# A change to a kernel

A Trainium2 kernel in raw Bass. Each change is traced through the code before it is run; then its result is given, and at the end why.

## The inputs

From the reference program:

~~~python
kernel_name = 'mk_metaformer_d2_conv_nchw128_r2_36a2cf'
~~~

The reference program's inputs, by name, type and shape:

~~~text
x: float32 [4, 64, 128, 128]
L0_conv_s_ll: float32 [64]
L0_conv_s_lh: float32 [64]
L0_conv_s_hl: float32 [64]
L0_conv_s_hh: float32 [64]
L0_conv_w1: float32 [64, 256]
L0_conv_b1: float32 [64]
L0_conv_w2: float32 [256, 64]
L0_conv_b2: float32 [256]
L0_ffn_gate_w: float32 [32, 64]
L0_ffn_gate_b: float32 [32]
L0_ffn_weight1: float32 [32, 65, 256]
L0_ffn_weight2: float32 [32, 257, 64]
L1_conv_w_ud: float32 [64, 64, 9]
L1_conv_w_du: float32 [64, 64, 9]
L1_conv_w_lr: float32 [64, 64, 9]
L1_conv_w_rl: float32 [64, 64, 9]
L1_ffn_router_w: float32 [64, 8]
L1_ffn_router_b: float32 [8]
L1_ffn_expert_w: float32 [8, 64, 64]
L1_ffn_expert_b: float32 [8, 64]
~~~

## The kernel

This version passes the check below. Parts that the changes do not touch are left out, as marked.

~~~python
import numpy as np
import concourse.bass as bass
from concourse import mybir
from contextlib import ExitStack
F32 = mybir.dt.float32
F32R = mybir.dt.float32r
BF16 = mybir.dt.bfloat16
U32 = mybir.dt.uint32
ACT = mybir.ActivationFunctionType
ALU = mybir.AluOpType
AXX = mybir.AxisListType.X
P = 128
B, C, H, W = 4, 64, 128, 128
HP, WP = H // 2, W // 2
JR = 4
N = JR * W
NG = HP // JR
CHUNKS = NG * B
SLOT = B * HP * WP
TOK = HP * W
E0, HID, K0 = 32, 256, 8
XBUFS = 10
E1 = 8
TAPS = 9
ND = 5
PAD = 8
SENTINEL = 2.0
EPS_C, EPS_T = 1e-6, 1e-5
def back(k, u, steps, unroll):
    return k + (u - steps) // unroll, (u - steps) % unroll
def valid(k, u, unroll, total):
    return not isinstance(k, int) or 0 <= k * unroll + u < total
def wait(engine, sem, count):
    if not isinstance(count, int) or count > 0:
        engine.wait_ge(sem, count)
def settle(engine, sem):
    engine.sem_inc(sem, 1)
def pipelined(engine, step, total, unroll, lag, tail=0, head=1):
# ... lines 39 to 49 left out
class Chain:
    def __init__(self, engine, sem, base=0, count=0):
        self.engine, self.sem, self.base, self.count = engine, sem, base, count
    def __call__(self, instruction):
        self.count += 1
        instruction.then_inc(self.sem, 1)
        self.engine.wait_ge(self.sem, self.base + self.count)
# ... lines 57 to 61 left out
class Mem:
    def __init__(self, nc, ctx, phase):
        self.nc, self.ctx, self.phase = nc, ctx, phase
    def sb(self, name, shape, dt=F32):
        return self.ctx.enter_context(self.nc.sbuf_tensor(f"{self.phase}_{name}", shape, dt))
    def ps(self, name, shape=(P, 512), dt=F32):
        return self.ctx.enter_context(self.nc.psum_tensor(f"{self.phase}_{name}", list(shape), dt))
    def sem(self, name):
        return self.ctx.enter_context(self.nc.semaphore(f"{self.phase}_{name}"))
    def sems(self, name, n):
        return [self.sem(f"{name}{i}") for i in range(n)]
MIX_LOADS = 2 + 12 + 1 + 2
def load_mixture(sp, g, a):
    def load(dst, src):
        sp.dma_start(dst, src, allow_slow_non_contiguous=True).then_inc(g.mix_loaded, 16)
# ... lines 77 to 84 left out
        self.tensor, self.at = tensor, at
# ... lines 86 to 95 left out
def setup_block0(nc, g, a):
    with ExitStack() as ctx:
# ... lines 98 to 110 left out
        loaded, ident_ready, const_ready = m.sem("loaded"), m.sem("ident"), m.sem("const")
        turned, gate_blocks, gate_centred = m.sem("turned"), m.sem("gblk"), m.sem("gcen")
        rec_ready, rec_turned, exp_ready, chain, done = (
            m.sem("rec"), m.sem("recT"), m.sem("es"), m.sem("chain"), m.sem("done"))
# ... lines 115 to 117 left out
        with nc.Block() as block:
            @block.sync
            def _(sp):
                def load(dst, src):
                    sp.dma_start(dst, src, allow_slow_non_contiguous=True).then_inc(loaded, 16)
# ... lines 123 to 142 left out
            def _(dve):
# ... lines 144 to 155 left out
                dve.tensor_tensor(g.Cm[:], g.ident, g.J[:], ALU.subtract).then_inc(const_ready, 1)
# ... lines 157 to 162 left out
                dve.tensor_scalar(bcomb[:], bcast(tmp[:, 2:4, 0:C], 2, 2), 0.5, None, ALU.mult).then_inc(rec_ready, 1)
# ... lines 164 to 185 left out
            def _(act):
                act.wait_ge(loaded, 16 * NL)
                act.activation(es[:], s4[:], ACT.Exp).then_inc(exp_ready, 1)
# ... lines 189 to 203 left out
def wavelet_mixer(nc, g, a):
    AHEAD = 3
    LAG = 5
    PAIRS = CHUNKS // 2
    with ExitStack() as ctx:
        m = Mem(nc, ctx, "wm")
        xc = [m.ps("xc0"), m.ps("xc1")]
        va, rec, tc, tt, lg, tv = (m.ps(n) for n in ("va", "rec", "tc", "tt", "lg", "tv"))
        xin, x1_out, tok_out = m.sems("xin", XBUFS), m.sems("x1o", XBUFS), m.sems("tko", 4)
        s = {n: m.sem(n) for n in (
# ... lines 214 to 217 left out
        exact_ready = m.sem("exact")
        xh, xl = ([m.sb(f"{n}{i}", [P, N], F32R) for i in range(2)] for n in ("xh", "xl"))
        sq_hi, sq_lo, Jr, Cmr = m.sb("sqh", [P, N], F32R), m.sb("sql", [P, N], F32R), g.Jr, m.sb("Cmr", [P, P], F32R)
        xr, sq, rr, nn, lowS, tsq, ts, trs = g.xr, g.sq, g.rr, g.nn, g.lowS, g.tsq, g.ts, g.trs
# ... lines 222 to 226 left out
        def buf(c):
            return xr[c % XBUFS]
        with nc.Block() as block:
            @block.sync
            def _(sp):
                def load(c):
                    wait(sp, x1_out[c % XBUFS], c // XBUFS * 16)
                    wait(sp, s["tturned"], c - XBUFS + 1)
                    wait(sp, s["logits"], (c - XBUFS) // 2 * 2 + 2)
                    for t in range(2):
                        sp.dma_start(buf(c)[t * C:t * C + C].rearrange("p (j w) -> p j w", j=JR),
                                     x_src[c % B, t][:, c // B * JR:c // B * JR + JR, :]).then_inc(xin[c % XBUFS], 16)
# ... lines 239 to 245 left out
                def store_x1(c):
                    wait(sp, s["x1"], c + 1)
                    sp.dma_start(g.x1s[c:c + 1].rearrange("t p n -> p (t n)"), buf(c)).then_inc(x1_out[c % XBUFS], 16)
                def store_tokens(c):
                    wait(sp, s["tcopied"], c + 1)
                    sp.dma_start(tok_dst[c % B][:, c // B * JR:c // B * JR + JR, :],
                                 ts[c % 4].rearrange("p (j x) -> p j x", j=JR)).then_inc(tok_out[c % 4], 16)
                for c in range(AHEAD):
                    load(c)
                for sem in g.setup_sems:
                    sp.sem_clear(sem)
# ... lines 257 to 265 left out
                for u in range(XBUFS):
                    sp.wait_ge(x1_out[u], 16 * len(range(u, CHUNKS, XBUFS)))
                for u in range(4):
                    sp.wait_ge(tok_out[u], 16 * (CHUNKS // 4))
            @block.tensor
            def _(pe):
                pe.wait_ge(exact_ready, 1)
                def centre(c):
                    wait(pe, s["xparts"], c + 1)
                    wait(pe, s["normed"], c - 1)
                    pe.matmul(xc[c % 2][:], Cmr[:], xh[c % 2][:], start=True, stop=False)
                    pe.matmul(xc[c % 2][:], Cmr[:], xl[c % 2][:], start=False, stop=True).then_inc(s["centred"], 1)
                def variance(c):
                    wait(pe, s["parts"], c + 1)
                    wait(pe, s["lnv"], c)
                    pe.matmul(va[:], Jr[:], sq_hi[:], start=True, stop=False)
                    pe.matmul(va[:], Jr[:], sq_lo[:], start=False, stop=True).then_inc(s["var"], 1)
                def low(c):
                    wait(pe, s["normed"], c + 1)
# ... lines 285 to 296 left out
                def token_variance(pair, c):
                    wait(pe, s["tsquared"], 2 * pair + 2)
                    wait(pe, s["low_s"], min(c + 1, CHUNKS))
# ... lines 300 to 303 left out
                def token_centre(c):
                    wait(pe, s["x1"], c + 1)
                    wait(pe, s["tsquared"], c)
                    pe.matmul(tc[:], g.Cm[:], buf(c), start=True, stop=True).then_inc(s["tcentred"], 1)
# ... lines 308 to 335 left out
            def _(act):
                load_ln_exp(nc, act)
                def square(c):
                    wait(act, s["centred"], c + 1)
                    wait(act, s["parts"], c - 1)
                    act.activation(sq[c % 2], xc[c % 2][:], ACT.Square).then_inc(s["squared"], 1)
                def log_of_variance(c):
                    wait(act, s["var"], c + 1)
                    wait(act, s["normed"], c - 1)
                    act.activation(rr[c % 2], va[:], ACT.Ln, bias=g.eps[:, 0:1]).then_inc(s["lnv"], 1)
                def rstd(c):
                    act.wait_ge(s["lnv"], c + 1)
                    act.activation(rr[c % 2], rr[c % 2], ACT.Exp, scale=-0.5).then_inc(s["rstd"], 1)
                def copy_low(c):
                    wait(act, s["low"], c + 1)
                    wait(act, s["rec"], c - 1)
                    act.activation(lowS[c % 2], tv[:, 0:N // 2], ACT.Identity, bias=g.b1[:]).then_inc(s["low_s"], 1)
                def token_rstd(pair):
                    wait(act, s["tvar"], 2 * pair + 2)
                    wait(act, s["glog"], pair)
                    act.activation(trs, tv[:], ACT.Ln, bias=g.eps[:, 1:2]).then_inc(s["tln"], 1)
                    act.wait_ge(s["tln"], pair + 1)
                    act.activation(trs, trs, ACT.Exp, scale=-0.5).then_inc(s["trstd"], 1)
                def token_square(c):
                    wait(act, s["tcentred"], c + 1)
                    wait(act, s["tvar"], c - 1)
                    act.activation(tsq[c % 2], tc[:], ACT.Square).then_inc(s["tsquared"], 1)
# ... lines 363 to 376 left out
            def _(pool):
                def low_of_square(c):
                    wait(pool, s["high"], c + 1)
                    pool.tensor_tensor(sq_lo[:], sq[c % 2], sq_hi[:].bitcast(F32), ALU.subtract).then_inc(s["parts"], 1)
                def low_of_x(c):
                    wait(pool, s["xhigh"], c + 1)
                    wait(pool, s["centred"], c - 1)
# ... lines 384 to 393 left out
            def _(dve):
                dve.tensor_copy(Cmr[:], g.Cm[:]).then_inc(exact_ready, 1)
                def high_of_x(c):
                    wait(dve, xin[c % XBUFS], c // XBUFS * 32 + 32)
                    wait(dve, s["centred"], c - 1)
                    dve.tensor_copy(xh[c % 2][:], buf(c)).then_inc(s["xhigh"], 1)
# ... lines 400 to 406 left out
                def high_of_square(c):
                    wait(dve, s["squared"], c + 1)
                    wait(dve, s["var"], c)
                    dve.tensor_copy(sq_hi[:], sq[c % 2]).then_inc(s["high"], 1)
                def normalise(c):
                    wait(dve, s["rstd"], c + 1)
                    wait(dve, s["low"], c - 1)
                    dve.tensor_tensor(nn[c % 2], xc[c % 2][:], rr[c % 2], ALU.mult).then_inc(s["normed"], 1)
# ... lines 415 to 418 left out
                def scale_logits(pair):
# ... lines 420 to 422 left out
                    at = p * (TOK + PAD) + k * N
                    dve.tensor_tensor(g.E[:, at:at + N], lg[:], trs, ALU.mult).then_inc(s["glog"], 1)
# ... lines 425 to 439 left out
def expert_choice(nc, g, a):
    with ExitStack() as ctx:
# ... lines 442 to 455 left out
        mean, var, pooled = v.take(2, K0), v.take(2, K0), v.take(2, C)
# ... lines 457 to 459 left out
        rows = m.sb("rows", [P, 2, K0], U32)
        psw, pso, psp, psh, pst = (m.ps(n) for n in ("psw", "pso", "psp", "psh", "pst"))
        chain, swap_ready, swapped, biased, exped, packed, swapped2, rows_ready, gathered = (
            m.sem(n) for n in ("chain", "swr", "sw", "nb", "exp", "pk", "sw2", "rows", "gath"))
        indexed, vln, vexp, pooled_r, poolT, pT_r, hid_r, hT_r, out_r, oT_r, outT_r, done = (
            m.sem(n) for n in ("mi", "vln", "vexp", "pool", "poolT", "pT", "hid", "hT", "out", "oT", "outT", "dn"))
        pair_of = [g.E[:, 0:TOK], g.E[:, TOK + PAD:2 * TOK + PAD]]
        padded = [g.E[:, 0:TOK + PAD], g.E[:, TOK:2 * TOK + PAD]]
        data_of = [e2[0][:, 0:TOK], e2[1][:, PAD:TOK + PAD]]
        with nc.Block() as block:
            @block.sync
            def _(sp):
                for sem in g.scan_sems[1][4:6]:
                    sp.sem_clear(sem)
            @block.vector
            def _(dve):
                link = Chain(dve, chain)
                link(dve.memset(g.D[:], 0.0))
                for q in range(4):
                    part = slice(q * E0, q * E0 + E0)
                    dve.memset(hpc[part], float(P * (q % 2)))
                    for p in range(2):
                        dve.memset(base[part, p:p + 1], float((2 * p + q // 2) * 2 * TOK + q % 2))
# ... lines 483 to 485 left out
                for b2 in range(2):
                    dve.tensor_tensor(sel64[:, b2 * E0:b2 * E0 + E0],
                                      g.ident[:, 2 * b2 * E0:2 * b2 * E0 + E0],
                                      g.ident[:, (2 * b2 + 1) * E0:(2 * b2 + 2) * E0], ALU.add)
# ... lines 490 to 498 left out
                link(dve.tensor_scalar(nb, mg, g.gate_b[:], -1.0, ALU.add, ALU.mult))
                dve.tensor_scalar(nb, nb, g.gate_b[:], None, ALU.add).then_inc(biased, 1)
# ... lines 501 to 506 left out
                for p in range(2):
                    last = dve.tensor_scalar(rows[:, p], own[:, p, K0:2 * K0], 2.0, base[:, p:p + 1],
                                             ALU.mult, ALU.add)
                last.then_inc(rows_ready, 1)
                dve.wait_ge(exped, 4)
                link(dve.scalar_tensor_tensor(jf, jf, float(P), own[:, :, K0:2 * K0], ALU.mult, ALU.add))
                dve.tensor_scalar(own[:, :, K0:2 * K0], jf, hpc, None, ALU.add).then_inc(packed, 1)
# ... lines 514 to 521 left out
                link(dve.tensor_tensor(cmp1, cmp1, cmp2, ALU.mult))
                link(dve.tensor_tensor(cmp2, them[0], mine[0], ALU.is_gt))
                link(dve.tensor_tensor(cmp1, cmp1, cmp2, ALU.add))
                link(dve.tensor_reduce(cnt, cmp1, AXX, ALU.add))
                dve.tensor_tensor(zt, own[:, :, 16], oth[:, :, 16], ALU.add)
                link(dve.tensor_tensor(chosen, cnt, bcast(thr, 1, 2), ALU.is_lt))
                dve.reciprocal(rz, zt)
                dve.tensor_tensor(lst, chosen, own[:, :, 0:K0], ALU.mult)
                link(dve.tensor_scalar(lst2, chosen, -SENTINEL, SENTINEL, ALU.mult, ALU.add))
                dve.tensor_tensor(wgt, lst, bcast(rz, 2, K0), ALU.mult)
                link(dve.tensor_tensor(lst2, lst2, lst, ALU.add))
                link(dve.match_replace(out=e2[0], in_to_replace=lst2[:, 0], in_values=padded[0], imm_value=0.0))
                dve.wait_ge(gathered, 16 * 2 * K0)
                link(dve.tensor_reduce(mean, gath, AXX, ALU.add))
                link(dve.tensor_scalar(mean, mean, 1.0 / C, None, ALU.mult))
                link(dve.tensor_tensor(xcg, gath, bcast(mean, 3, C), ALU.subtract))
                link(dve.tensor_tensor(sqg, xcg, xcg, ALU.mult))
                link(dve.tensor_reduce(var, sqg, AXX, ALU.add))
                dve.tensor_scalar(var, var, 1.0 / C, None, ALU.mult).then_inc(vln, 1)
                dve.wait_ge(vexp, 2)
                link(dve.tensor_tensor(wgt, wgt, var, ALU.mult))
                link(dve.tensor_tensor(xcg, xcg, bcast(wgt, 3, C), ALU.mult))
                dve.tensor_reduce(pooled, xcg.rearrange("p a k c -> p a c k"), AXX, ALU.add
                                  ).then_inc(pooled_r, 1)
                dve.wait_ge(poolT, 1)
                dve.tensor_copy(pT[0:C], psp[0:C, 0:P]).then_inc(pT_r, 1)
                link(dve.match_replace(out=e2[1], in_to_replace=lst2[:, 1], in_values=padded[1], imm_value=0.0))
                for p in range(2):
                    dve.tensor_tensor(pair_of[p], pair_of[p], data_of[p], ALU.subtract).then_inc(done, 1)
                dve.wait_ge(out_r, 1)
                src = psp[0:C, 256:256 + E0 * B].rearrange("p (e a b) -> p a b e", e=E0, a=2)
                for h in range(2):
                    last = dve.tensor_copy(oT[0:C, :, :, h], src)
                last.then_inc(oT_r, 1)
                dve.wait_ge(outT_r, 1)
                for b in range(B):
# ... lines 558 to 564 stand in the diff
            @block.scalar
            def _(act):
                load_ln_exp(nc, act)
                act.wait_ge(biased, 1)
                for p in range(2):
                    act.activation(own[:, p, 0:K0], mx[:, p], ACT.Exp, bias=nb[:, p:p + 1]).then_inc(exped, 1)
                for p in range(2):
                    act.wait_ge(indexed, p + 1)
                    act.activation(pair_of[p], pair_of[p], ACT.Exp, bias=nb[:, p:p + 1],
                                   accum_out=own[:, p, 16:17]).then_inc(exped, 1)
                act.wait_ge(vln, 1)
                act.activation(var, var, ACT.Ln, bias=g.eps[:, 1:2]).then_inc(vexp, 1)
                act.wait_ge(vexp, 1)
                act.activation(var, var, ACT.Exp, scale=-0.5).then_inc(vexp, 1)
# ... lines 579 to 582 left out
            def _(pool):
                pool.wait_ge(rows_ready, 1)
                for p in range(2):
                    for i in range(K0):
                        pool.indirect_dma_start(
                            out=gath[:, p, i, :], out_offset=None,
                            in_=g.x1tok.rearrange("b j w (h c) -> (b j w h) c", h=2),
                            in_offset=bass.IndirectOffsetOnAxis(ap=rows[:, p, i:i + 1], axis=0),
                        ).then_inc(gathered, 16)
            @block.tensor
            def _(pe):
# ... lines 594 to 606 left out
                for e in range(E0):
                    for t in range(2):
                        at = (t * E0 + e) * B
                        last = pe.matmul(psh[:, at:at + B], g.W1[0:C + 1, e, t * P:t * P + P],
                                         pooled_of[:, e], start=True, stop=True)
                last.then_inc(hid_r, 1)
                pe.wait_ge(hT_r, 1)
                out = psp[0:C, 256:256 + E0 * B]
                pe.matmul(out, g.w2bias, sele[0:E0].rearrange("p e b -> p (e b)"),
                          start=True, stop=False, skip_group_check=True)
                for e in range(E0):
                    for t in range(2):
                        last = pe.matmul(out[:, e * B:e * B + B], g.W2[:, e, t, :], hT[:, t, e * B:e * B + B],
                                         start=False, stop=(e == E0 - 1 and t == 1), skip_group_check=True)
                last.then_inc(out_r, 1)
                pe.wait_ge(oT_r, 1)
                for p in range(2):
                    last = pe.transpose(pst[:, p * C:p * C + C], oT[0:C, p].rearrange("p b h e -> p (b h e)"),
# ... lines 625 to 638 stand in the diff
        s.update(zip(("hi", "full", "lo", "conv"), g.scan_sems[0][:4]))
        s.update(zip(("high", "parts"), g.setup_sems[0:2]))
        Xv = g.X[:].rearrange("p (s n) -> p s n", s=2)
        Xl = g.X[:].rearrange("p (s b j w) -> p s b j w", s=2, b=B, j=HP)
        early = [Xv[:, 1, (b + 1) * HP * WP - N:(b + 1) * HP * WP] for b in range(B)]
        late = [g.E[:, b * N:b * N + N] for b in range(B)]
        inner = slice(2, 2 + 64)
# ... lines 646 to 689 stand in the diff
                            pe.matmul(out, t[:, d * P:d * P + P], g.yh[:, :, d:d + 64],
                                      start=(t is g.Tlo[0] and d == 0), stop=False)
                    pe.wait_ge(s["lo"], n)
                    for d in range(ND):
# ... lines 694 to 798 stand in the diff
        v = Views(g.X, 0)
        wn = {i: v.take(2, C * TAPS, parts=C) if in_x else m.sb(f"wn{i}", [C, 2, C * TAPS]) for i in passes}
        wf = [v.take(TAPS, C) if in_x else m.sb(f"wf{i}", [P, TAPS, C]) for i in range(2)]
        ident = v.take(P) if in_x else m.sb("id", [P, P])
        loads = 16 * 2 * len(passes)
        psa, psb = ([m.ps(f"{n}{i}") for i in range(2)] for n in ("a", "b"))
        loaded, idr, turned, copied, chain, done, pads = g.weight_sems
        A8 = 8
        def blocks(t, pi):
            Tv = t.rearrange("p (d po c) -> p d po c", d=ND, po=2)
            rows = slice(pi * C, pi * C + C)
            if pi == 0:
                return [(Tv[rows, 0:5, 0, :], 0, 5), (Tv[rows, 1:5, 1, :], 1, 4)]
            return [(Tv[rows, 0:4, 0, :], 1, 4), (Tv[rows, 0:5, 1, :], 0, 5)]
        with nc.Block() as block:
# ... lines 814 to 839 left out
            def _(dve):
                link = Chain(dve, chain)
                dve.tensor_tensor(ident[:], g.Cm[:], g.J[:], ALU.add).then_inc(idr, 1)
                if not in_x:
                    dve.memset(g.rt[:], 0.0).then_inc(pads, 1)
                for t in (g.yh, g.yl):
                    dve.memset(t[:].bitcast(F32), 0.0).then_inc(pads, 1)
                for n, i in enumerate(passes):
# ... lines 848 to 856 left out
                    for pi in range(2):
                        his = blocks(g.Thi[i][:], pi)
                        for (dst, t0, taps), (hi, _, _) in zip(blocks(g.Tlo[i][:], pi), his):
                            last = dve.tensor_tensor(dst, wf[n % 2][pi * C:pi * C + C, t0:t0 + 2 * taps - 1:2, :],
                                                     hi.bitcast(F32), ALU.subtract)
# ... lines 862 to 864 left out
def scan_pass(nc, g, a, i):
    vertical, reverse, turn = i < 2, i % 2 == 1, i == 1
    with ExitStack() as ctx:
        m = Mem(nc, ctx, f"s{i}")
        ps = [m.ps(f"ps{r}") for r in range(2)]
        hi_ready, full_ready, lo_ready, conv_done, turned, staged = g.scan_sems[i % 2]
        Xv = g.X[:].rearrange("p (s b j w) -> p s b j w", s=2, b=B, j=HP)
        LINES = 128
        RING = 4
        xs = None if vertical else [m.sb(f"xs{r}", [P, B, 64]) for r in range(RING)]
        def line(j, slot):
            if vertical:
                return Xv[:, slot, :, bass.ds(j, 1), :].rearrange("p b j w -> p b (j w)")
            return Xv[:, slot, :, :, bass.ds(j, 1)].rearrange("p b j w -> p b (j w)")
        def place(n):
            k, r = divmod(n, 2)
            return (63 - k, 1 - r) if reverse else (k, r)
        inner = slice(2, 2 + 64)
        with nc.Block() as block:
            if i in (1, 2):
                @block.sync
                def _(sp):
                    for sem in g.scan_sems[1 - i % 2]:
                        sp.sem_clear(sem)
# ... lines 889 to 891 left out
            def _(pe):
                def step(k, r):
                    n = 2 * k + r
                    out = ps[r][:, 0:B * 64].rearrange("p (b w) -> p b w", b=B)
# ... lines 896 to 910 left out
            def _(dve):
# ... lines 912 to 916 left out
                def step(n):
# ... lines 918 to 922 left out
                    conv = ps[n % 2][:, 0:B * 64].rearrange("p (b w) -> p b w", b=B)
                    dve.scalar_tensor_tensor(g.yh[:, :, inner], conv, 0.0, x, ALU.max, ALU.add
                                             ).then_inc(hi_ready, 1)
                    full = x
                    if turn:
                        full = g.ybuf[slot][:]
# ... lines 929 to 954 left out
            else:
                @block.scalar
                def _(act):
                    stored = turned
                    def fetch(n):
                        wait(act, stored, n - RING)
                        act.activation(xs[n % RING][:], line(*place(n)), ACT.Copy).then_inc(staged, 1)
                    def store(n):
                        act.wait_ge(full_ready, n)
                        act.wait_ge(lo_ready, n + 1)
                        act.activation(line(*place(n)), xs[n % RING][:], ACT.Copy).then_inc(stored, 1)
# ... lines 966 to 971 left out
def top2_mixture(nc, g, a, y_out):
    G2 = 2 * E1
    BLOCKS = 6
    ROWS = BLOCKS * G2
    TILES = N // P
# ... lines 977 to 980 left out
    PAIRS = CHUNKS // 2
# ... lines 982 to 984 left out
    with ExitStack() as ctx:
        m = Mem(nc, ctx, "tm")
        rx = m.sb("rx", [P, TW])
        rev, bb = m.sb("rev", [P, E1]), m.sb("bb", [ROWS, 2, C])
        rbias, wexp, bn = g.rbias, g.wexp, g.bn
        bhi, bias = m.sb("bhi", [ROWS, 2 * C], F32R), m.sb("bias", [ROWS, 2 * C], F32R)
# ... lines 991 to 993 left out
        x2 = [[m.sb(f"x2_{u}{i}", [P, N]) for i in range(2)] for u in range(2)]
# ... lines 995 to 1009 left out
        x2_in, nd_in = ([[m.sem(f"{n}{u}{i}") for i in range(2)] for u in range(2)] for n in ("x2i", "nd"))
        y_st = m.sems("yst", 2)
        s = {n: m.sem(n) for n in (
# ... lines 1013 to 1015 left out
        chain, pool_chain, act_chain, chain0, prep_done = (
            m.sem(n) for n in ("chain", "pchain", "achain", "chain0", "prepd"))
        Xv = g.X[:].rearrange("p (s n) -> p s n", s=2)
        x_dst = y_out.rearrange("b c (j t) w -> b t c j w", t=2)
        wide = [P, GR, E1]
        def xview(t, i):
            k, u = divmod(t, 2)
            at = (2 * u + i) * HP * WP + k * (JR * WP)
# ... lines 1024 to 1028 left out
        STEPS = PAIRS + 5
# ... lines 1030 to 1032 left out
        with nc.Block() as block:
            @block.sync
            def _(sp):
                def load_x2(t, i):
                    n = 2 * t + i
                    wait(sp, s["x3"], n - 3)
                    sp.dma_start(x2[t % 2][i][:], g.x2s[n:n + 1].rearrange("t p n -> p (t n)")).then_inc(x2_in[t % 2][i], 16)
# ... lines 1040 to 1070 left out
                for i in range(2):
                    sp.wait_ge(y_st[i], 16 * 2 * PAIRS)
            @block.tensor
            def _(pe):
                pe.wait_ge(prep_done, 1)
                def centre(t, i):
                    n = 2 * t + i
                    wait(pe, s["xparts"], n + 1)
                    wait(pe, s["readA"], n)
                    pe.matmul(bankA[:], Cmr[:], xh[:], start=True, stop=False)
                    pe.matmul(bankA[:], Cmr[:], xl[:], start=False, stop=True).then_inc(s["centred"], 1)
                def tiles(t, i):
                    n = 2 * t + i
                    wait(pe, s["xcs"], n + 1)
                    for bank, t0, done, free in order:
# ... lines 1086 to 1088 left out
                        for v in range(2):
                            at = (t0 + v) * P
# ... lines 1091 to 1093 left out
                def turn_gates(t, i, read):
                    wait(pe, s["gates"], t + 1)
                    wait(pe, s["gcopied"], 2 * t + i)
                    wait(pe, s["readB"], min(read, CHUNKS))
# ... lines 1098 to 1102 left out
                def broadcast(t, q):
# ... lines 1104 to 1107 left out
                    for h in range(2):
                        at = h * E1 + 2 * ep
# ... lines 1110 to 1144 left out
            def _(act):
                load_ln_exp(nc, act)
                def high_part(t, i):
                    n = 2 * t + i
                    wait(act, s["x3"], n + 1)
                    wait(act, s["centred"], n)
                    act.activation(xh[:].rearrange("p (v n) -> p v n", v=2), xview(t, i), ACT.Copy
                                   ).then_inc(s["xhigh"], 1)
                def copy_centred(t, i):
                    n = 2 * t + i
                    wait(act, s["centred"], n + 1)
# ... lines 1156 to 1158 left out
                def read_tiles(t, i):
                    n = 2 * t + i
                    if i == 0:
                        wait(act, s["lnv"], t)
                        wait(act, s["logits_used"], t)
                    for bank, t0, done, free in order:
                        wait(act, s[done], n + 1)
                        rows = (i * TILES + t0) * 2
# ... lines 1167 to 1177 left out
                def rstd(t):
                    act.activation(LV[:], V[:], ACT.Ln, bias=g.eps[:, 1:2], scale=1.0 / C).then_inc(s["lnv"], 1)
                    wait(act, s["gates"], t - 1)
                    act.wait_ge(s["lnv"], t + 1)
                    act.activation(R[t % 2][:], LV[:], ACT.Exp, scale=-0.5).then_inc(s["rstd"], 1)
# ... lines 1183 to 1188 left out
                for t in range(STEPS):
# ... lines 1190 to 1197 left out
                    if now(t - 1):
                        wait(act, s["shifted"], t)
                        act.activation(EX[:], L[:], ACT.Exp).then_inc(s["exp"], 1)
# ... lines 1201 to 1210 left out
            def _(pool):
                def x3(t, i):
                    wait(pool, x2_in[t % 2][i], (t // 2) * 16 + 16)
                    xv = xview(t, i).rearrange("p v (j w) -> p v j w", j=JR)
                    pool.tensor_tensor(xv, natural(x2[t % 2][i][:]), xv, ALU.add).then_inc(s["x3"], 1)
# ... lines 1216 to 1220 left out
                def scale(t):
                    wait(pool, s["rstd"], t + 1)
                    wait(pool, s["logits"], 4 * t + 4)
                    pool.tensor_tensor(L[:], L0[:], over(R[t % 2][:]), ALU.mult).then_inc(s["logits_used"], 1)
# ... lines 1225 to 1227 left out
                def weigh(t):
# ... lines 1229 to 1232 left out
                    pool.tensor_tensor(F1[:], F1[:], EX[:], ALU.mult).then_inc(s["weighed"], 1)
                def split(t):
# ... lines 1235 to 1246 left out
                    pool.tensor_tensor(gp[u][:, :, 2], gp[u][:, :, 1].bitcast(F32), none, ALU.add).then_inc(s["gates"], 1)
# ... lines 1248 to 1265 left out
            def _(dve):
                link = Chain(dve, chain0)
                dve.memset(zero[:], 0.0)
                dve.wait_ge(g.mix_loaded, 16 * MIX_LOADS)
# ... lines 1270 to 1282 left out
                flat = bb[:].rearrange("p h c -> p (h c)")
                link(dve.tensor_copy(bhi[:], flat))
                dve.tensor_copy(bias[2 * G2:4 * G2], bhi[2 * G2:4 * G2].bitcast(F32))
                link(dve.tensor_tensor(bias[4 * G2:ROWS], flat[4 * G2:ROWS], bhi[4 * G2:ROWS].bitcast(F32),
                                       ALU.subtract))
                dve.memset(m1[:], 0.0).then_inc(prep_done, 1)
                dve.wait_ge(prep_done, 1)
                def z_of(t, q):
                    i, ep = divmod(q, EP)
# ... lines 1292 to 1295 left out
                    dve.tensor_tensor(Z[q % 4][:], pg[q % 2][:].rearrange("p (h n) -> p h n", h=2), nd[t % 2][i][:],
                                      ALU.mult).then_inc(s["z"], 1)
                def y_of(t, i):
# ... lines 1299 to 1301 left out
                    dve.tensor_tensor(natural(yo[i][:]), po[i][:].rearrange("p (v j w) -> p v j w", v=2, j=JR),
                                      xview(t, i).rearrange("p v (j w) -> p v j w", j=JR), ALU.add
                                      ).then_inc(s["y"], 1)
                def choose(t, n):
# ... lines 1306 to 1313 left out
                    elif n == 1:
                        before(1)
                        dve.tensor_tensor(L[:], L[:], over(m1[:]), ALU.subtract).then_inc(s["shifted"], 1)
                    elif n == 2:
                        dve.wait_ge(s["shifted"], t + 1)
                        linked(dve.scalar_tensor_tensor(A_[:], L[:], 0.0, revb, ALU.is_equal, ALU.mult), 2)
                    elif n == 3:
                        before(2)
                        linked(dve.tensor_reduce(m1[:], A_[:], AXX, ALU.max), 3)
                    elif n == 4:
# ... lines 1324 to 1326 left out
                    elif n == 5:
                        wait(dve, s["exp"], t + 1)
                        before(4)
                        linked(dve.scalar_tensor_tensor(L[:], F1[:], NEVER, L[:], ALU.mult, ALU.add), 5)
                    elif n == 6:
                        before(5)
                        linked(dve.tensor_reduce(m1[:], L[:], AXX, ALU.max), 6)
                    elif n == 7:
                        before(6)
                        linked(dve.tensor_tensor(A_[:], L[:], over(m1[:]), ALU.is_equal), 7)
                    elif n == 8:
                        before(7)
                        linked(dve.tensor_tensor(A_[:], A_[:], revb, ALU.mult), 8)
                    elif n == 9:
                        before(8)
                        linked(dve.tensor_reduce(m1[:], A_[:], AXX, ALU.max), 9)
                    elif n == 10:
                        before(9)
                        dve.tensor_tensor(F2[:], A_[:], over(m1[:]), ALU.is_equal).then_inc(s["chosen"], 1)
                    elif n == 11:
                        wait(dve, s["weighed"], t + 1)
                        linked(dve.tensor_reduce(total[:], F1[:], AXX, ALU.add), 10)
                    elif n == 12:
# ... lines 1350 to 1352 left out
                for t in range(STEPS):
# ... lines 1354 to 1366 left out
                            y_of(t - 3, 0)
class Shared:
    pass
def metaformer_kernel(nc, a, out):
    g = Shared()
    with ExitStack() as ctx:
        m = Mem(nc, ctx, "g")
        g.x1s = nc.dram_tensor("x1s", [CHUNKS, P, N], F32).ap()
        g.x1tok = nc.dram_tensor("x1tok", [B, HP, W, P], F32).ap()
        g.x2s = nc.dram_tensor("x2s", [CHUNKS, P, N], F32).ap()
        g.Cm, g.Jr = m.sb("Cm", [P, P]), m.sb("J", [P, P], F32R)
        g.J = g.Jr[:].bitcast(F32)
# ... lines 1379 to 1386 stand in the diff
        v = Views(g.X, 0)
        g.xr = [v.take(N) for _ in range(XBUFS)]
        g.sq, g.rr, g.nn, g.tsq = ([v.take(N) for _ in range(2)] for _ in range(4))
        g.lowS = [v.take(N // 2) for _ in range(2)]
        g.ts = [v.take(N) for _ in range(4)]
        g.trs = v.take(N)
        v = Views(g.X, 2 * (TOK + PAD))
        g.W1, g.W2 = v.take(E0, HID), v.take(E0, 2, C)
        g.ident, g.Alow, g.Brec, g.Gc = v.take(P), v.take(2, C), v.take(2, P), v.take(2 * E0)
        g.w2bias = v.take(C, parts=E0)
        g.small_at = v.at
        with ExitStack() as early:
            me = Mem(nc, early, "g")
# ... lines 1400 to 1411 stand in the diff
            g.yh, g.yl = mm.sb("yh", [P, B, 68], F32R), mm.sb("yl", [P, B, 68], F32R)
            g.ybuf = [mm.sb(f"yb{r}", [P, B, 64]) for r in range(2)]
            scan_weights(nc, g, a, (1, 2, 3), False)
            for i in (1, 2, 3):
                scan_pass(nc, g, a, i)
        top2_mixture(nc, g, a, out)
_INPUTS = {"x": "x", "s_ll": "L0_conv_s_ll", "s_lh": "L0_conv_s_lh", "s_hl": "L0_conv_s_hl",
           "s_hh": "L0_conv_s_hh", "w1": "L0_conv_w1", "b1": "L0_conv_b1", "w2": "L0_conv_w2",
           "b2": "L0_conv_b2", "gate_w": "L0_ffn_gate_w", "gate_b": "L0_ffn_gate_b",
           "weight1": "L0_ffn_weight1", "weight2": "L0_ffn_weight2", "w_ud": "L1_conv_w_ud",
           "w_du": "L1_conv_w_du", "w_lr": "L1_conv_w_lr", "w_rl": "L1_conv_w_rl",
# ... lines 1423 to 1437 left out
~~~

## The check

Each version is built for the chip and then run in the instruction-level simulator with its race detector on. The run must end, and the outputs must be finite and agree with the reference within bounds. A version can fail by a data race, a semaphore race, a deadlock, NaN or inf, wrong values, a read of memory that it has not written, or a refusal by the build. The simulator fills memory that was never written with NaN and refuses most reads of bytes that still belong to an earlier tile.

## Change 1, to the kernel above

~~~diff
--- before.py
+++ after.py
@@ -558,7 +558,7 @@
                     p, b2 = divmod(b, 2)
                     for h in range(2):
                         q = slice((2 * b2 + h) * E0, (2 * b2 + h + 1) * E0)
-                        last = dve.tensor_scalar(g.D[q, b, h * C:h * C + C], pst[q, p * C:p * C + C],
+                        last = dve.tensor_scalar(g.D[q, p, h * C:h * C + C], pst[q, p * C:p * C + C],
                                                  rz[q, p:p + 1], None, ALU.mult)
                 last.then_inc(done, 1)
                 dve.wait_ge(done, 3)
@@ -625,14 +625,17 @@
                                         g.ident[0:C, 0:C])
                 last.then_inc(outT_r, 1)
 def apply_and_first_scan(nc, g, a):
-    LINES = 2 * JR
-    BEHIND = LINES + 2
-    SWITCH = NG // 2
+    BEHIND = 11
+    LINES = 128
+    PAIRS = CHUNKS // 2
+    STEPS = (LINES + BEHIND + 3) // 4
+    SWITCH = CHUNKS // 2
     with ExitStack() as ctx:
         m = Mem(nc, ctx, "af")
-        sq_hi, sq_lo, Jr = m.sb("sqh", [P, N], F32R), m.sb("sql", [P, N], F32R), g.Jr
-        dl, vv = m.ps("dl"), m.ps("vv")
-        xc = [m.ps(f"xc{b}") for b in range(B)]
+        sq_hi, sq_lo, Jr = [m.sb(f"sqh{i}", [P, N], F32R) for i in range(2)], m.sb("sql", [P, N], F32R), g.Jr
+        dl = [m.ps(f"dl{i}") for i in range(2)]
+        vv = dl[1]
+        xc = [m.ps(f"xc{u}", (P, 2 * N))[:].rearrange("p (h n) -> p h n", h=2)[:, :, 0:N // 2] for u in range(2)]
         ps = [m.ps(f"ps{r}") for r in range(2)]
         xin, x2_out = m.sems("xin", B), m.sems("x2o", B)
         s = {n: m.sem(n) for n in ("delta", "x2", "centred", "squared", "var", "lnv", "rstd", "normed")}
@@ -646,44 +649,36 @@
         sq_early = [Xv[:, 0, (b + 1) * HP * WP - N:(b + 1) * HP * WP] for b in range(2)]
         sq_late = [g.E[:, (B + b) * N:(B + b) * N + N] for b in range(2)]
         def sq(n):
-            return (sq_late if n // B >= SWITCH else sq_early)[n % 2]
-        def run(engine, body):
-            for k in range(NG + 1):
-                body(k, late if k >= SWITCH else early, late if k + 1 >= SWITCH else early)
-        def lines(k):
-            return [(j, LINES * k - BEHIND + j) for j in range(LINES + 2 if k == NG else LINES)]
-        def exists(k):
-            return k < NG
+            return (sq_late if n >= SWITCH else sq_early)[n % 2]
+        def buf(n):
+            return (late if n >= SWITCH else early)[n % B]
+        def halves(t):
+            return t.rearrange("p (h n) -> p h n", h=2)
+        def line(t, i):
+            n = 4 * t - BEHIND + i
+            return n if 0 <= n < LINES else None
         with nc.Block() as block:
             @block.sync
             def _(sp):
-                def load(k, b, buf):
-                    wait(sp, x2_out[b], k * 16)
-                    settle(sp, g.settled)
-                    wait(sp, s["centred"], k * B + b - B + 1)
-                    sp.dma_start(buf[b], g.x1s[bass.ds(k * B + b, 1)].rearrange("t p n -> p (t n)")
-                                 ).then_inc(xin[b], 16)
-                def body(k, buf, following):
-                    for b in range(B):
-                        if exists(k):
-                            if b < 2:
-                                load(k, b + 2, buf)
-                            elif exists(k + 1):
-                                load(k + 1, b - 2, following)
-                            wait(sp, s["x2"], k * B + b + 1)
-                            sp.dma_start(g.x2s[bass.ds(k * B + b, 1)].rearrange("t p n -> p (t n)"),
-                                         buf[b]).then_inc(x2_out[b], 16)
+                def load(n):
+                    wait(sp, x2_out[n % B], n // B * 16)
+                    wait(sp, s["centred"], n - B + 1)
+                    sp.dma_start(buf(n), g.x1s[n:n + 1].rearrange("t p n -> p (t n)")).then_inc(xin[n % B], 16)
                 for sem in g.weight_sems:
                     sp.sem_clear(sem)
-                for b in range(2):
-                    load(0, b, early)
-                run(sp, body)
+                for n in range(2):
+                    load(n)
+                for n in range(CHUNKS):
+                    if n + 2 < CHUNKS:
+                        load(n + 2)
+                    wait(sp, s["x2"], n + 1)
+                    sp.dma_start(g.x2s[n:n + 1].rearrange("t p n -> p (t n)"), buf(n)).then_inc(x2_out[n % B], 16)
                 for b in range(B):
                     sp.wait_ge(x2_out[b], 16 * NG)
             @block.tensor
             def _(pe):
-                def convolve(j, n):
-                    out = ps[j % 2][:, 0:B * 64].rearrange("p (b w) -> p b w", b=B)
+                def convolve(n):
+                    out = ps[n % 2][:, 0:B * 64].rearrange("p (b w) -> p b w", b=B)
                     pe.wait_ge(s["hi"], n)
                     for t in (g.Tlo[0], g.Thi[0]):
                         for d in range(ND):
@@ -694,105 +689,118 @@
                         last = pe.matmul(out, g.Thi[0][:, d * P:d * P + P], g.yl[:, :, d:d + 64],
                                          start=False, stop=(d == ND - 1))
                     last.then_inc(s["conv"], 1)
-                def delta(k, b):
-                    wait(pe, s["x2"], k * B + b)
-                    pe.matmul(dl[:], g.D[:, b], g.E[:, bass.ds((b // 2) * (TOK + PAD) + k * N, N)],
-                              start=True, stop=True).then_inc(s["delta"], 1)
-                def centre(k, b, buf):
-                    wait(pe, s["x2"], k * B + b + 1)
-                    wait(pe, s["normed"], k * B + b + 1 - B)
-                    src = buf[b].rearrange("p (q v) -> p v q", v=2)
-                    for h in range(2):
-                        for v in range(2):
-                            last = pe.matmul(xc[b][v * C:v * C + C, h * (N // 2):(h + 1) * (N // 2)],
-                                             g.Cm[:, h * C:h * C + C], src[:, v], start=True, stop=True)
+                def delta(n):
+                    k, p = divmod(n // 2, 2)
+                    at = p * (TOK + PAD) + k * N
+                    wait(pe, s["x2"], n)
+                    wait(pe, s["lnv"], n - 1)
+                    for i in range(2):
+                        last = pe.matmul(dl[i][:], g.D[i * C:i * C + C, p], g.E[i * C:i * C + C, at:at + N],
+                                         start=True, stop=True)
+                    last.then_inc(s["delta"], 2)
+                def centre(n):
+                    wait(pe, s["x2"], n + 1)
+                    wait(pe, s["normed"], n - 1)
+                    src = buf(n).rearrange("p (q v) -> p v q", v=2)
+                    for h, v in ((0, 0), (1, 1), (0, 1), (1, 0)):
+                        rows = slice(h * C, h * C + C)
+                        last = pe.matmul(xc[n % 2][v * C:v * C + C, h], g.Cm[rows, rows], src[rows, v],
+                                         start=True, stop=True)
                     last.then_inc(s["centred"], 1)
                 def variance(n):
+                    wait(pe, s["parts"], n + 1)
+                    wait(pe, s["high"], n + 1)
                     wait(pe, s["lnv"], n)
-                    wait(pe, s["high"], n + 1)
-                    pe.matmul(vv[:], Jr[:], sq_hi[:], start=True, stop=False)
-                    wait(pe, s["parts"], n + 1)
+                    wait(pe, s["x2"], min(n // 2 * 2 + (4 if n % 2 else 2), CHUNKS))
+                    pe.matmul(vv[:], Jr[:], sq_hi[n % 2][:], start=True, stop=False)
                     pe.matmul(vv[:], Jr[:], sq_lo[:], start=False, stop=True).then_inc(s["var"], 1)
-                def body(k, buf, following):
-                    for j, n in lines(k):
-                        if n >= 1:
-                            convolve(j, n)
-                        b = j // 2
-                        if j % 2 == 0 and exists(k):
-                            delta(k, b)
-                        if j % 2 == 0 and (exists(k) or j == 0) and k * B + b > 0:
-                            variance(k * B + b - 1)
-                        if j % 2 == 1 and exists(k):
-                            centre(k, b, buf)
-                run(pe, body)
+                for t in range(STEPS):
+                    for i in range(4):
+                        n = line(t, i)
+                        if n is not None and n >= 1:
+                            convolve(n)
+                        if i == 0 and t < PAIRS:
+                            delta(2 * t)
+                        if i == 1 and t < PAIRS:
+                            centre(2 * t)
+                        if i == 2 and 1 <= t <= PAIRS:
+                            variance(2 * t - 1)
+                        if i == 3 and t < PAIRS:
+                            variance(2 * t)
+                            centre(2 * t + 1)
             @block.scalar
             def _(act):
                 load_ln_exp(nc, act)
-                def body(k, buf, following):
-                    for b in range(B):
-                        n = k * B + b
-                        if (exists(k) or b == 0) and n > 0:
-                            wait(act, s["var"], n)
-                            old = sq(n - 1)
-                            act.activation(old, vv[:], ACT.Ln, bias=g.eps[:, 0:1]).then_inc(s["lnv"], 1)
-                            act.wait_ge(s["lnv"], n)
-                            act.activation(old, old, ACT.Exp, scale=-0.5).then_inc(s["rstd"], 1)
-                        if exists(k):
-                            wait(act, s["centred"], n + 1)
-                            wait(act, s["normed"], n - 1)
-                            act.activation(sq(n), xc[b][:], ACT.Square).then_inc(s["squared"], 1)
-                            wait(act, s["var"], n)
-                            act.activation(sq_hi[:], xc[b][:], ACT.Square).then_inc(s["high"], 1)
-                run(act, body)
+                def square(n):
+                    wait(act, s["centred"], n + 1)
+                    wait(act, s["normed"], n - 1)
+                    act.activation(halves(sq(n)), xc[n % 2], ACT.Square).then_inc(s["squared"], 1)
+                    wait(act, s["var"], n - 1)
+                    act.activation(halves(sq_hi[n % 2][:]), xc[n % 2], ACT.Square).then_inc(s["high"], 1)
+                def rstd(n):
+                    wait(act, s["var"], n + 1)
+                    act.activation(sq(n), vv[:], ACT.Ln, bias=g.eps[:, 0:1]).then_inc(s["lnv"], 1)
+                    act.wait_ge(s["lnv"], n + 1)
+                    act.activation(sq(n), sq(n), ACT.Exp, scale=-0.5).then_inc(s["rstd"], 1)
+                for t in range(PAIRS + 1):
+                    if t < PAIRS:
+                        square(2 * t)
+                    if t >= 1:
+                        rstd(2 * t - 1)
+                    if t < PAIRS:
+                        rstd(2 * t)
+                        square(2 * t + 1)
             @block.gpsimd
             def _(pool):
                 for n in range(CHUNKS):
+                    pool.wait_ge(s["high"], n + 1)
                     pool.wait_ge(s["squared"], n + 1)
                     wait(pool, s["var"], n)
-                    pool.wait_ge(s["high"], n + 1)
-                    pool.tensor_tensor(sq_lo[:], sq(n), sq_hi[:].bitcast(F32), ALU.subtract).then_inc(s["parts"], 1)
+                    pool.tensor_tensor(sq_lo[:], sq(n), sq_hi[n % 2][:].bitcast(F32), ALU.subtract
+                                       ).then_inc(s["parts"], 1)
             @block.vector
             def _(dve):
                 def split(x, n):
+                    wait(dve, s["full"], n)
                     dve.wait_ge(s["hi"], n + 1)
-                    wait(dve, s["full"], n)
                     dve.tensor_tensor(g.yl[:, :, inner], x, g.yh[:, :, inner].bitcast(F32), ALU.subtract
                                       ).then_inc(s["lo"], 1)
-                def scan_line(k, j, n):
-                    jj = JR * k - BEHIND // 2 + j // 2
-                    x = Xl[:, j % 2, :, bass.ds(jj, 1), :].rearrange("p b j w -> p b (j w)")
-                    if j == 2:
-                        wait(dve, s["normed"], k * B)
+                def scan_line(n):
+                    x = Xl[:, n % 2, :, n // 2:n // 2 + 1, :].rearrange("p b j w -> p b (j w)")
                     if n == 0:
+                        wait(dve, s["normed"], B)
                         dve.tensor_copy(g.yh[:, :, inner], x).then_inc(s["hi"], 1)
                         split(x, 0)
                         return
-                    conv = ps[j % 2][:, 0:B * 64].rearrange("p (b w) -> p b w", b=B)
+                    conv = ps[n % 2][:, 0:B * 64].rearrange("p (b w) -> p b w", b=B)
                     dve.wait_ge(s["conv"], n)
+                    if n % (2 * JR) == 0:
+                        wait(dve, s["normed"], (n // (2 * JR) + 1) * B)
                     dve.scalar_tensor_tensor(g.yh[:, :, inner], conv, 0.0, x, ALU.max, ALU.add
                                              ).then_inc(s["hi"], 1)
                     dve.scalar_tensor_tensor(x, conv, 0.0, x, ALU.max, ALU.add).then_inc(s["full"], 1)
                     split(x, n)
-                def norm(k, b, n):
-                    kk, bb = back(k, b, 1, B)
-                    wait(dve, s["rstd"], n + 1)
-                    at = bb * HP * WP + kk * (JR * WP)
-                    dve.tensor_tensor(Xv[:, :, bass.ds(at, JR * WP)],
-                                      xc[bb][:].rearrange("p (s n) -> p s n", s=2),
-                                      sq(n).rearrange("p (s n) -> p s n", s=2), ALU.mult
+                def add_delta(n):
+                    dve.wait_ge(s["delta"], n + 1)
+                    dve.wait_ge(xin[n % B], n // B * 16 + 16)
+                    dve.tensor_tensor(buf(n), dl[n % 2][:], buf(n), ALU.add).then_inc(s["x2"], 1)
+                def norm(n):
+                    k, b = divmod(n, B)
+                    at = b * HP * WP + k * (JR * WP)
+                    dve.wait_ge(s["rstd"], n + 1)
+                    dve.tensor_tensor(Xv[:, :, at:at + JR * WP], xc[n % 2], halves(sq(n)), ALU.mult
                                       ).then_inc(s["normed"], 1)
-                def body(k, buf, following):
-                    for j, n in lines(k):
-                        if n >= 0:
-                            scan_line(k, j, n)
-                        b = j // 2
-                        if j % 2 == 0 and exists(k):
-                            wait(dve, s["delta"], k * B + b + 1)
-                            wait(dve, xin[b], k * 16 + 16)
-                            dve.tensor_tensor(buf[b], dl[:], buf[b], ALU.add).then_inc(s["x2"], 1)
-                        if j % 2 == 1 and (exists(k) or j == 1) and k * B + b > 0:
-                            norm(k, b, k * B + b - 1)
-                run(dve, body)
+                for t in range(STEPS):
+                    for i in range(4):
+                        n = line(t, i)
+                        if n is not None:
+                            scan_line(n)
+                        if i < 2 and t < PAIRS:
+                            add_delta(2 * t + i)
+                        if i == 2 and 1 <= t <= PAIRS:
+                            norm(2 * t - 1)
+                        if i == 3 and t < PAIRS:
+                            norm(2 * t)
 def scan_weights(nc, g, a, passes, in_x):
     with ExitStack() as ctx:
         m = Mem(nc, ctx, f"sw{passes[0]}")
@@ -1379,8 +1387,7 @@
         g.eps = m.sb("eps", [P, 2])
         g.b1, g.b2c, g.gate_b = m.sb("b1", [P, 1]), m.sb("b2c", [P, 2]), m.sb("gate_b", [P, 1])
         g.experts_loaded, g.settled = m.sem("experts_loaded"), m.sem("settled")
-        g.wexp, g.bn = m.sb("wexp", [P, E1 // 2, C]), m.sb("bn", [12 * E1, C])
-        g.rbias, g.rt, g.mix_loaded = m.sb("rbias", [P, E1]), m.sb("rt", [P, 2 * E1]), m.sem("mix_loaded")
+        g.mix_loaded = m.sem("mix_loaded")
         g.weight_sems = [m.sem(f"w_{n}") for n in ("ld", "id", "tn", "cp", "ch", "dn", "pads")]
         g.scan_sems = [[m.sem(f"{n}{r}") for n in ("hi", "full", "lo", "conv", "turned", "staged")] for r in range(2)]
         g.X = m.sb("X", [P, 2 * SLOT])
@@ -1400,12 +1407,14 @@
             g.E = me.sb("E", [P, 2 * TOK + PAD])
             setup_block0(nc, g, a)
             wavelet_mixer(nc, g, a)
-            g.D = me.sb("D", [P, B, P])
+            g.D = me.sb("D", [P, B // 2, P])
             expert_choice(nc, g, a)
             g.Thi, g.Tlo = ({0: me.sb(n, [P, ND * P], F32R)} for n in ("Th", "Tl"))
             g.yh, g.yl = me.sb("yh0", [P, B, 68], F32R), me.sb("yl0", [P, B, 68], F32R)
             scan_weights(nc, g, a, (0,), True)
             apply_and_first_scan(nc, g, a)
+        g.wexp, g.bn = m.sb("wexp", [P, E1 // 2, C]), m.sb("bn", [12 * E1, C])
+        g.rbias, g.rt = m.sb("rbias", [P, E1]), m.sb("rt", [P, 2 * E1])
         with ExitStack() as mid:
             mm = Mem(nc, mid, "g")
             g.Thi, g.Tlo = ({i: mm.sb(f"{n}{i}", [P, ND * P], F32R) for i in (1, 2, 3)} for n in ("Thi", "Tlo"))
~~~

### Trace

1. Hunks in order.
- Expert output: `g.D[q, b, ...]` becomes `g.D[q, p, ...]`.
- Constants and memory in `apply_and_first_scan`: `sq_hi` doubled, `dl` two banks, `vv = dl[1]`, `xc` two tensors of `(P, 2 * N)`; `sq` changed, `buf`, `halves`, `line` added.
- Sync: loads and stores in one loop over `n`, `settle` gone.
- Tensor: K=64 `delta` and `centre`, new waits in `variance`, new schedule.
- Scalar and vector: regrouped in pairs of chunks; gpsimd: waits reordered, `sq_hi[n % 2]`.
- Top level: `wexp`, `bn`, `rbias`, `rt` allocated after `early` closes; `g.D` is `[P, B // 2, P]`.

2. Is D still right? For b=(p,b2), `q = slice((2 * b2 + h) * E0, ...)`, so b2=0 fills partitions 0-63 and b2=1 fills 64-127 of the same `D[:, p]`, in column block h. The eight writes are disjoint and the `memset(g.D[:], 0.0)` covers the rest. `delta(n)` takes `divmod(n // 2, 2)`: n=6 gives k=1, p=1, and i selects b=2p+i. `g.D[i * C:..., p]` against `g.E[i * C:..., at:at + N]` contracts exactly the rows that were nonzero before. Both operands start at partition 64i, so the row tile agrees.

3. Do PSUM banks fit, and do row tiles collide? `dl` 2, `xc` 2 x 4 KiB = 4 banks, `ps` 2: eight. `xc[u]` viewed `(h n)` with 0:256 puts h in its own bank. The Trainium skill's PSUM page says that different row tiles must not write one bank at once. In `centre` the row tile is h and the bank is h for each of (0,0), (1,1), (0,1), (1,0). In `delta` row tile i writes `dl[i]`. Each matmul group stays inside one bank, with 256 or 512 columns.

4. `g.Cm[rows, rows]` drops the off-diagonal blocks. Cm is ident minus J. C is 64 and a partition holds (t, c), as `buf(c)[t * C:t * C + C]` shows; a norm over C channels makes J block diagonal in 64s. The line that fills J is left out. The same J serves a 64-channel variance on layout `v*C`, consistent with two blocks.

5. Can `vv = dl[1]` be overwritten while in use? `delta(2t)` waits `lnv >= 2t-1`, so Ln of chunk 2t-2, the last variance before it on PE, has read the bank; it also waits `x2 >= 2t`, so both old deltas are read. `variance(2t-1)` waits `x2 >= 2t+2` (n=1: 0+4=4) and `variance(2t)` waits `2t+2`, so both adds of the pair are finished. n=63 gives min(66, 64)=64. Each variance waits `lnv >= n`. The two engines never share the bank.

6. `last.then_inc(s["delta"], 2)`: after pair t the count is 2t+2. `add_delta(2t)` needs 2t+1, `add_delta(2t+1)` needs 2t+2; both are met by that one increment. The first matmul carries none, but the tensor-engine page states that MATMULs complete in program order, so the last one covers it. The overview gives compute increments as 1; whether the builder accepts 2 on a matmul is not settled by an explicit rejection. The Bass description says they "can" increment by 1, and `then_inc` takes the amount as an argument. This remains a small risk.

7. Deadlock, first trips. t=0: PE `delta(0)`; DVE `add_delta(0)`, then `add_delta(1)`; PE `centre(0)`; ACT `square(0)`; Pool; PE `variance(0)` with x2=2; ACT `rstd(0)`; PE `centre(1)`; ACT `square(1)`; DVE `norm(0)`.
t=1: `delta(2)` needs x2=2, lnv=1, both there. `centre(2)` needs normed=1, there. ACT `square(2)` precedes `rstd(1)`: it needs centred=3, normed=1, and var=1 for `sq_hi[0]`; all are reached without `rstd(1)`. `variance(1)` needs x2=4 from DVE slots 0 and 1. `variance(2)` needs lnv=2 (after `rstd(1)`) and parts=3 (Pool after var=2). `centre(3)` needs normed=2 from slot 2. No cycle; later t repeat it.

8. Scan lines interleaved. `line(t, i)` = 4t-11+i; line 0 is t=2, i=3. DVE line n needs conv n, issued by PE in the same slot ahead of that slot's other work; PE conv n needs hi and lo of line n-1, from the earlier DVE slot, ahead of that slot's add or norm. Slot 3 at t: PE passes `variance(2t-1)`, which needs adds from DVE slots 0 and 1, already issued. Slot 1: PE passes `delta(2t)`, which needs earlier ACT work only. Slot 0: PE passes `centre(2t-1)`, needing normed=2t-2, issued in slot 2 of t-1. All clear.

9. Does a line read X before it is normalised? For n=8m, 4t+i=8m+11 gives t=2m+2, i=3. By then slot 2 has issued `norm(4m+3)`, making normed 4m+4, exactly `(n // 8 + 1) * B`. So the self-wait neither hangs nor falls short. Line 120 is t=32, where `norm(63)` was issued in slot 2. STEPS=142//4=35; t=34, i=2 is line 127, and i=3 is None. Every chunk and line runs once.

10. Buffer reuse. `sq(n)` waits `normed >= n-1`, so norm n-2 has read it. `sq_hi[n % 2]` waits `var >= n-1`, so variance n-2 and Pool's read are over. `sq_lo` waits `var >= n`. `xc[n % 2]` waits `normed >= n-1`. `yh`/`yl` are rewritten only after conv n, and conv n+2 into the same `ps` bank follows hi of line n+1, which sits behind the `full` wait of line n. `split` waits hi before subtracting.

11. DMA. `load(n)` waits `x2_out[n % B]` at n//B*16: n=4 needs 16, store 0. Store n-4 is already issued by then, and `centred >= n-3` covers PE's read. `add_delta` waits `xin` at n//B*16+16, and no two loads of one slot are in flight. At n=32 `buf` moves to E columns 0..2047 and `sq_late` to 2048..3071; deltas of k=0..5 ended by chunk 23. Early buffers sit at elements 3584.., first normalised over at n=56, after their last store was waited for by the loads of 36..39, which DVE consumed.

12. Moved tensors. `load_mixture` fills `g.wexp` and its fellows, its call site left out; `dve.memset(g.rt[:], 0.0)` sits under `if not in_x`, which runs only after the new allocation, and `top2_mixture` comes later. An earlier caller would break the build, yet `rt` being cleared there points to loading there. Space in the early phase: +2048 for `sq_hi`, -1024 for D, -1024-256-32-64 for the moved ones: 352 bytes less per partition.

13. Operands. ACT reads `xc` as [P, 2, 256] across two banks into the matching `halves`; DVE `norm` and `add_delta` each take one PSUM input. Removing `settle` takes away an increment on `g.settled`; no printed line of this function waits on it.

14. No fault found. The riskiest new access is `vv` sharing `dl[1]`, closed by `wait(pe, s["x2"], min(...))` together with `wait(pe, s["lnv"], n - 1)` in `delta`. Leftover doubt is the increment by 2 and the unseen call of `load_mixture`. The version is expected to pass.

Verdict before the run: it passes the check (chance of passing: 80 in 100).

### Result

The version passed the check. It also gave the right result on a Trainium2 chip.

## Why change 1 passed

A near version failed with a data race:

~~~text
PsumBankConflict: PSUM bank conflict (core 0): DVE READ(af_xc) and the earlier Activation READ(af_xc) both use PSUM bank 3, partitions 0-31, and nothing orders them: the earlier instruction is Activation instruction #400 and engine DVE is only synchronized with Activation instructions through #398.
Prior Instruction I-8755 : ACT Activation out=[dt.float32r@af_sqh1_set:[[512, 128], [1, 512]]] in=[dt.float32@af_xc_set+256:[[1024, 128], [512, 2], [1, 256]], 0, 1, 0] func=ActivationFunctionType.Square  update:S[su_loaded]++1
[cut]
~~~

From that version to this one:

~~~diff
--- before.py
+++ after.py
@@ -634,6 +634,7 @@
         m = Mem(nc, ctx, "af")
         sq_hi, sq_lo, Jr = [m.sb(f"sqh{i}", [P, N], F32R) for i in range(2)], m.sb("sql", [P, N], F32R), g.Jr
-        dl, vv = [m.ps(f"dl{i}") for i in range(2)], m.ps("vv")
-        xc = m.ps("xc", (P, 2 * N))[:].rearrange("p (h u n) -> p h u n", h=2, u=2)
+        dl = [m.ps(f"dl{i}") for i in range(2)]
+        vv = dl[1]
+        xc = [m.ps(f"xc{u}", (P, 2 * N))[:].rearrange("p (h n) -> p h n", h=2)[:, :, 0:N // 2] for u in range(2)]
         ps = [m.ps(f"ps{r}") for r in range(2)]
         xin, x2_out = m.sems("xin", B), m.sems("x2o", B)
@@ -693,4 +694,5 @@
                     at = p * (TOK + PAD) + k * N
                     wait(pe, s["x2"], n)
+                    wait(pe, s["lnv"], n - 1)
                     for i in range(2):
                         last = pe.matmul(dl[i][:], g.D[i * C:i * C + C, p], g.E[i * C:i * C + C, at:at + N],
@@ -703,5 +705,5 @@
                     for h, v in ((0, 0), (1, 1), (0, 1), (1, 0)):
                         rows = slice(h * C, h * C + C)
-                        last = pe.matmul(xc[v * C:v * C + C, h, n % 2], g.Cm[rows, rows], src[rows, v],
+                        last = pe.matmul(xc[n % 2][v * C:v * C + C, h], g.Cm[rows, rows], src[rows, v],
                                          start=True, stop=True)
                     last.then_inc(s["centred"], 1)
@@ -710,4 +712,5 @@
                     wait(pe, s["high"], n + 1)
                     wait(pe, s["lnv"], n)
+                    wait(pe, s["x2"], min(n // 2 * 2 + (4 if n % 2 else 2), CHUNKS))
                     pe.matmul(vv[:], Jr[:], sq_hi[n % 2][:], start=True, stop=False)
                     pe.matmul(vv[:], Jr[:], sq_lo[:], start=False, stop=True).then_inc(s["var"], 1)
@@ -732,7 +735,7 @@
                     wait(act, s["centred"], n + 1)
                     wait(act, s["normed"], n - 1)
-                    act.activation(halves(sq(n)), xc[:, :, n % 2], ACT.Square).then_inc(s["squared"], 1)
+                    act.activation(halves(sq(n)), xc[n % 2], ACT.Square).then_inc(s["squared"], 1)
                     wait(act, s["var"], n - 1)
-                    act.activation(halves(sq_hi[n % 2][:]), xc[:, :, n % 2], ACT.Square).then_inc(s["high"], 1)
+                    act.activation(halves(sq_hi[n % 2][:]), xc[n % 2], ACT.Square).then_inc(s["high"], 1)
                 def rstd(n):
                     wait(act, s["var"], n + 1)
@@ -786,5 +789,5 @@
                     at = b * HP * WP + k * (JR * WP)
                     dve.wait_ge(s["rstd"], n + 1)
-                    dve.tensor_tensor(Xv[:, :, at:at + JR * WP], xc[:, :, n % 2], halves(sq(n)), ALU.mult
+                    dve.tensor_tensor(Xv[:, :, at:at + JR * WP], xc[n % 2], halves(sq(n)), ALU.mult
                                       ).then_inc(s["normed"], 1)
                 for t in range(STEPS):
~~~

The easiest place to break is DVE `norm(n)` beside ACT `square(n + 1)`. On ACT, `square(2t+1)` follows `rstd(2t)`, and `norm(2t)` waits only for `rstd`, so both may run together.

The line that keeps this safe is `xc = [m.ps(f"xc{u}", (P, 2 * N))...]`: each chunk parity owns two banks. `norm(2t)` reads `xc[0]` while ACT reads `xc[1]`. Reuse is ordered by `wait(pe, s["normed"], n - 1)` in `centre`.

The near version had one `xc`, with parity picking half of a bank: `xc[:, :, n % 2]`. Its message names an ACT Square that reads `af_xc` at offset 256 and writes `af_sqh1`, so an odd chunk's second Square. It is #400, while DVE is synchronized through #398, likely the Exp of `rstd(2t)`; the DVE read is then likely `norm(2t)`. Both touch bank 3 in different columns. The deciding rule is in the message and agrees with the Trainium skill's PSUM page: two engines may not read one bank and quadrant at once, even at disjoint columns.

Separate pairs raise `xc` from two banks to four. With `vv = dl[1]` the total is eight. That sharing is closed by `wait(pe, s["lnv"], n - 1)` and `wait(pe, s["x2"], min(...))`.

The trace in hindsight. The forecast was right. Step 3 counted the four `xc` banks and step 5 ordered `vv` against `dl[1]` correctly. Step 10 closed only the reuse of `xc[n % 2]`; the overlap of `norm(n)` with `square(n + 1)`, where the near version broke, was never tested.

Step 11 is false at "waited for by the loads of 36..39": the last early chunks are 28 to 31, and `load(32)` already waits for 32 // 4 * 16 = 128, the eighth store of its slot. Loads 32 to 35 do this; the conclusion stands. Step 8 is also wrong that `delta(2t)` needs "earlier ACT work only": it waits `x2 >= 2t` as well, for DVE adds that were issued in the trip before, so no cycle follows.

The result settles step 6's doubt about `then_inc(s["delta"], 2)`. Steps 4 and 12 rested on left-out lines, J's fill and the `load_mixture` call; the pass is consistent with both.

To carry over. When alternating chunks are pipelined through PSUM on two engines, check that the two parities lie in different banks, not just different columns; where another tensor is folded into a bank to make room, check waits in both directions.
